# A change to a kernel

A Trainium2 kernel in Tile for eight cores. Each change is traced through the code before it is run; then its result is given, and at the end why.

## The inputs

From the reference program:

~~~python
kernel_name = 'mk_seq_postln_d1_jaxref_r8_49287e'
~~~

The reference program's inputs, by name, type and shape, before any split over the cores:

~~~text
L0_attn_hidden_states: bfloat16 [4, 512, 256]
L0_attn_w_qkv: bfloat16 [768, 256]
L0_attn_w_o: bfloat16 [256, 256]
L0_ffn_router_w: bfloat16 [256, 16]
L0_ffn_W1: bfloat16 [16, 256, 512]
L0_ffn_W2: bfloat16 [16, 512, 256]
~~~

## The kernel

This version passes the check below.

~~~python
import concourse.bass as bass
from concourse import mybir
AF = mybir.ActivationFunctionType
OP = mybir.AluOpType
BF = mybir.dt.bfloat16
F32 = mybir.dt.float32
AX = mybir.AxisListType
NH, NE, CAP, EPS = 16, 16, 64, 1e-5
def input_shard_spec():
    return {"L0_attn_hidden_states": (("core_a", "core_b"), None, None)}
def kernel(tc, ins, outs):
    nc = tc.nc
    x = ins["L0_attn_hidden_states"]
    wqkv, wo, rw = ins["L0_attn_w_qkv"], ins["L0_attn_w_o"], ins["L0_ffn_router_w"]
    W1, W2 = ins["L0_ffn_W1"], ins["L0_ffn_W2"]
    out = outs[0]
    import numpy as np
    mtab = np.zeros((2, 128, 2), np.float32)
    mtab[0, :, 1] = 1.0
    mtab[1, :, 0] = 1.0
    mdram = nc.inline_tensor(mtab, name="slot5_owner")
    PS = bass.MemoryType.PSUM
    from contextlib import ExitStack
    es = ExitStack()
    cst = es.enter_context(tc.tile_pool(name="cst", bufs=1))
    big = es.enter_context(tc.tile_pool(name="big", bufs=1))
    wk = es.enter_context(tc.tile_pool(name="wk", bufs=2))
    wq_sb = big.tile([128, 6, 256], BF, name="wq_sb")
    wq_v = wqkv.rearrange("(b p) h -> p b h", p=128)
    x_sb = big.tile([128, 4, 256], BF, name="x_sb")
    msk = cst.tile([128, 2], F32, name="msk")
    w1_sb = big.tile([128, NE, 2, 512], BF, name="w1_sb")
    w2_sb = big.tile([128, NE, 4, 256], BF, name="w2_sb")
    wo_sb = big.tile([128, 2, 256], BF, name="wo_sb")
    raug = cst.tile([128, 2, 17], BF, name="raug")
    nc.sync.dma_start(out=x_sb[:], in_=x[0].rearrange("(b p) h -> p b h", p=128))
    nc.scalar.dma_start(out=wq_sb[:, 0:4], in_=wq_v[:, 0:4])
    nc.sync.dma_start(out=wq_sb[:, 4:6], in_=wq_v[:, 4:6])
    nc.sync.dma_start(out=wo_sb[:], in_=wo.rearrange("(b p) h -> p b h", p=128))
    nc.sync.dma_start(out=raug[:, :, 0:16], in_=rw.rearrange("(b p) e -> p b e", p=128))
    for e0, e1 in ((0, 4), (4, 8), (8, 12), (12, 16)):
        nc.sync.dma_start(out=w1_sb[:, e0:e1], in_=W1[e0:e1].rearrange("e (b p) f -> p e b f", p=128))
    hs = nc.sync.partition_id() % 2
    nc.sync.dma_start(out=msk[:], in_=mdram[bass.ds(hs, 1), :, :].rearrange("o p c -> (o p) c"))
    for e0, e1 in ((0, 4), (4, 8), (8, 12), (12, 14), (14, 16)):
        nc.sync.dma_start(out=w2_sb[:, e0:e1], in_=W2[e0:e1].rearrange("e (b p) f -> p e b f", p=128))
    hv = nc.vector.partition_id() % 2
    ha = nc.scalar.partition_id() % 2
    hp_ = nc.tensor.partition_id() % 2
    nc.scalar.preload_act_table(AF.Exp)
    warm = cst.tile([128, 512], BF, name="warm")
    nc.vector.memset(warm[:], 0.0)
    ident = cst.tile([128, 128], BF, name="ident")
    nc.gpsimd.memset(ident[:], 1.0)
    nc.gpsimd.affine_select(out=ident[:], in_=ident[:], compare_op=OP.is_equal, fill=0.0, base=0,
                            pattern=[[-1, 128]], channel_multiplier=1)
    hmask = cst.tile([128, 8], F32, name="hmask")
    nc.gpsimd.memset(hmask[:], 0.25)
    nc.gpsimd.affine_select(out=hmask[:], in_=hmask[:], compare_op=OP.is_ge, fill=0.0, base=0,
                            pattern=[[-16, 8]], channel_multiplier=1)
    nc.gpsimd.affine_select(out=hmask[:], in_=hmask[:], compare_op=OP.is_ge, fill=0.0, base=15,
                            pattern=[[16, 8]], channel_multiplier=-1)
    causal = cst.tile([128, 128], BF, name="causal")
    nc.gpsimd.memset(causal[:], 1.0)
    nc.gpsimd.affine_select(out=causal[:], in_=causal[:], compare_op=OP.is_ge, fill=0.0, base=0,
                            pattern=[[1, 128]], channel_multiplier=-1)
    v_sb = big.tile([128, 4, NH, 17], BF, name="v_sb")
    nc.gpsimd.memset(v_sb[:, :, :, 16:17], 1.0)
    below = cst.tile([128, 128], BF, name="below")
    nc.gpsimd.memset(below[:], 1.0)
    nc.gpsimd.affine_select(out=below[:], in_=below[:], compare_op=OP.is_gt, fill=0.0, base=0,
                            pattern=[[1, 128]], channel_multiplier=-1)
    ones = cst.tile([128, 128], BF, name="ones")
    nc.gpsimd.memset(ones[:], 1.0)
    mhalf = cst.tile([128, 1], F32, name="mhalf")
    nc.gpsimd.memset(mhalf[:], -0.5)
    nc.gpsimd.memset(raug[:, :, 16:17], 1.0 / 256)
    slotno = cst.tile([128, CAP, NE], BF, name="slotno")
    nc.gpsimd.iota(slotno[:], pattern=[[1, CAP], [0, NE]], base=-256, channel_multiplier=0,
                   allow_small_or_imprecise_dtypes=True)
    wT = big.tile([128, 2, 768], BF, name="wT")
    xT = big.tile([128, 4, 2, 128], BF, name="xT")
    woM = big.tile([128, 2, 273], BF, name="woM")
    qm = big.tile([128, 2, 8, 256], BF, name="qm")
    qs = big.tile([128, 2, 256], BF, name="qs")
    kT = big.tile([128, 2, 512], BF, name="kT")
    v5 = big.tile([128, 2, NH * 17], BF, name="v5")
    csum = cst.tile([128, 16], F32, name="csum")
    at = big.tile([128, 2, 256], BF, name="at")
    atT = big.tile([128, 2, 2, 128], BF, name="atT")
    x1h = big.tile([128, 2, 256], BF, name="x1h")
    sel = big.tile([128, 2, CAP, NE], BF, name="sel")
    selw = big.tile([128, 2, CAP, NE], BF, name="selw")
    selT = big.tile([128, 2, 8, 128], BF, name="selT")
    xsT = big.tile([128, 2, NE, CAP], BF, name="xsT")
    hT = big.tile([128, NE, 4, CAP], BF, name="hT")
    y_sb = big.tile([128, 8, 256], BF, name="y_sb")
    fin = [big.tile([128, 256], BF, name=f"fin{a}") for a in range(2)]
    every = [big.tile([128, 8, 256], BF, name=f"every{a}") for a in range(2)]
    top = cst.tile([128, 2, NE], BF, name="top")
    ET = mybir.EngineType
    es.enter_context(tc.manual_schedule(engines={ET.PE, ET.Activation, ET.DVE, ET.Pool, ET.SP}))
    ps = es.enter_context(tc.tile_pool(name="ps", bufs=2, space=PS, reuse_waits="tile"))
    def bank(dt=F32, tag="m"):
        return ps.tile([128, 512 if dt == F32 else 1024], dt, name=tag, tag=tag)
    def double(dt=F32):
        return ps.tile([128, 1024 if dt == F32 else 2048], dt, name="sc", tag="sc")
    vcopy = nc.vector.tensor_copy
    acopy = nc.scalar.copy
    spare = bank(tag="o")
    def busy(n, cols=512):
        for _ in range(n):
            nc.tensor.matmul(spare[:, 0:cols], lhsT=warm[:, 0:128], rhs=warm[:, 0:cols])
    busy(6)
    o_ps = [ps.tile([128, NH, 17], F32, name="o", tag="o") for i in range(2)]
    def chunks(ap):
        return ap.rearrange("p d (b c) -> p d b c", c=128)
    def transposes(tv, src, blks):
        tv = tv.rearrange("p (d b c) -> p d b c", d=2, b=len(blks))
        for i, b in enumerate(blks):
            for d in range(2):
                nc.tensor.transpose(tv[:, d, i, :], src[:, b, d * 128:(d + 1) * 128], ident[:])
        return tv
    tx = double(BF)
    for b in range(4):
        for d in range(2):
            c0 = (b * 2 + d) * 128
            nc.tensor.transpose(tx[:, c0:c0 + 128], x_sb[:, b, d * 128:(d + 1) * 128], ident[:])
    def slot(eng, s, off):
        eng(xT[:, s].rearrange("p d c -> p (d c)"), tx[:, bass.ds(off, 256)])
    slot(vcopy, 0, hv * 256)
    slot(vcopy, 1, 768 - hv * 256)
    slot(acopy, 2, 256 - ha * 256)
    slot(acopy, 3, 512 - ha * 512)
    tw = double(BF)
    vcopy(chunks(wT[:])[:, :, 0:3:2], transposes(tw[:, 0:512], wq_sb, [0, 2]))
    acopy(chunks(wT[:])[:, :, 1:4:2], transposes(tw[:, 1024:1536], wq_sb, [1, 3]))
    def project(t):
        qk = double()
        for d in range(2):
            nc.tensor.matmul(qk[:, 0:256], lhsT=wT[:, d, t * 128:(t + 1) * 128], rhs=xT[:, 0:2, d, :],
                             start=(d == 0), stop=(d == 1))
        for s0 in (0, 2):
            for d in range(2):
                nc.tensor.matmul(qk[:, 512 + s0 * 128:768 + s0 * 128],
                                 lhsT=wT[:, d, 256 + t * 128:256 + (t + 1) * 128], rhs=xT[:, s0:s0 + 2, d, :],
                                 start=(d == 0), stop=(d == 1))
        return qk
    def heads(t, js, eng):
        for j in js:
            eng.tensor_scalar(out=qm[:, t, j, :], in0=qs[:, t, :], scalar1=hmask[:, j:j + 1], scalar2=None,
                              op0=OP.mult)
    KB = {"AA": 0, "BA": 0, "BB": 128, "BC": 256, "55": 384}
    VB = {"AA": 0, "BA": 0, "BB": 1, "BC": 2}
    units = [("AA", 0), ("55", 0), ("AA", 1), ("55", 1), ("BB", 0), ("BA", 0), ("BC", 0), ("BB", 1), ("BA", 1),
             ("BC", 1)]
    started = [False, False]
    scs, pts = {}, {}
    def scores(u):
        kind, t = units[u]
        sc = scs[u] = double()
        q0 = 128 - hp_ * 128 if kind == "55" else 0 if kind == "AA" else 128
        for g in range(2):
            nc.tensor.matmul(sc[:, g * 512:(g + 1) * 512], lhsT=kT[:, t, KB[kind]:KB[kind] + 128],
                             rhs=qm[:, t, 4 * g:4 * g + 4, bass.ds(q0, 128)])
    def expo(u, pieces=1):
        pt = pts[u] = wk.tile([128, 8, 128], BF, name="pt", bufs=4)
        pf = pt[:].rearrange("p j c -> p (j c)")
        n = 1024 // pieces
        for i in range(pieces):
            r = nc.scalar.activation(pf[:, i * n:(i + 1) * n], scs[u][:, i * n:(i + 1) * n], AF.Exp)
        return r
    def mask(u, eng):
        pt = pts[u]
        eng.tensor_tensor(out=pt[:], in0=pt[:], in1=causal[:, None, :].to_broadcast([128, 8, 128]), op=OP.mult)
    def pv(u, tiles=(0, 1)):
        kind, t = units[u]
        for a in tiles:
            if kind != "55" and a != (kind[0] == "B"):
                continue
            for j in range(8):
                hh = t * 8 + j
                v = v5[:, a, hh * 17:hh * 17 + 17] if kind == "55" else v_sb[:, VB[kind], hh, :]
                nc.tensor.matmul(o_ps[a][:, hh, :], lhsT=pts[u][:, j, :], rhs=v, start=not started[a],
                                 stop=(u == 3 + 6 * a), skip_group_check=True)
                started[a] = True
    qk0 = project(0)
    vcopy(qs[:, 0, :], qk0[:, 0:256])
    acopy(kT[:, 0, 0:256], qk0[:, 512:768])
    heads(0, range(4), nc.vector)
    acopy(kT[:, 0, 256:512], qk0[:, 768:1024])
    qk1 = project(1)
    heads(0, range(4, 8), nc.vector)
    tv = transposes(bank(BF)[:, 0:512], wq_sb, [4, 5])
    acopy(chunks(wT[:])[:, :, 4:6], tv)
    scores(0)
    expo(0, 2)
    mask(0, nc.gpsimd)
    vcopy(qs[:, 1, :], qk1[:, 0:256])
    vps = []
    for g in range(2):
        v_ps = bank()
        vps.append(v_ps)
        for i in range(2):
            for d in range(2):
                nc.tensor.matmul(v_ps[:, i * 256:(i + 1) * 256], lhsT=xT[:, 2 * g + i, d, :],
                                 rhs=wT[:, d, 512:768], start=(d == 0), stop=(d == 1))
    scores(1)
    expo(1)
    acopy(kT[:, 1, :], qk1[:, 512:1024])
    heads(1, range(4), nc.vector)
    heads(1, range(4, 8), nc.vector)
    for g in range(2):
        vcopy(v_sb[:, 2 * g:2 * g + 2, :, 0:16], vps[g][:].rearrange("p (b h c) -> p b h c", b=2, h=NH))
    for i in range(2):
        nc.vector.tensor_scalar(out=v5[:, i, :], in0=v_sb[:, 3].rearrange("p h c -> p (h c)"),
                                scalar1=msk[:, i:i + 1], scalar2=None, op0=OP.mult)
    scores(2)
    expo(2)
    mask(2, nc.gpsimd)
    pv(0)
    scores(3)
    expo(3)
    pv(1)
    tv = transposes(bank(BF)[:, 0:512], wo_sb, [0, 1])
    vcopy(chunks(woM[:, :, 0:256]), tv)
    m_ps = bank()
    for t in range(2):
        for o in range(2):
            nc.tensor.matmul(m_ps[:, t * 17:(t + 1) * 17], lhsT=wo_sb[:, o, t * 128:(t + 1) * 128],
                             rhs=raug[:, o, :], start=(o == 0), stop=(o == 1))
    for o in range(2):
        nc.tensor.matmul(m_ps[:, 64:80], lhsT=ones[:], rhs=raug[:, o, 0:16], start=(o == 0), stop=(o == 1))
    vcopy(woM[:, :, 256:273], m_ps[:, 0:34].rearrange("p (t c) -> p t c", t=2))
    vcopy(csum[:], m_ps[:, 64:80])
    def stats(src):
        st = wk.tile([128, 6], F32, name="st")
        nc.vector.bn_stats(st[:], src)
        mv = wk.tile([128, 2], F32, name="mv")
        nc.vector.bn_aggr(mv[:], st[:])
        ve = wk.tile([128, 1], F32, name="ve")
        nc.vector.tensor_scalar_add(ve[:], mv[:, 1:2], EPS)
        rstd = wk.tile([128, 1], F32, name="rstd", bufs=4)
        nc.gpsimd.tensor_tensor(out=rstd[:], in0=ve[:], in1=mhalf[:], op=OP.pow)
        return mv, rstd
    def shift(mv, rstd):
        nb = wk.tile([128, 1], F32, name="nb", bufs=4)
        nc.vector.scalar_tensor_tensor(out=nb[:], in0=mv[:, 0:1], scalar=-1.0, in1=rstd[:], op0=OP.mult, op1=OP.mult)
        return nb
    def attn_out(a, t):
        rec = wk.tile([128, 8, 1], F32, name="rec")
        nc.vector.reciprocal(rec[:], o_ps[a][:, t * 8:t * 8 + 8, 16:17])
        nc.vector.tensor_tensor(out=at[:, a, t * 128:(t + 1) * 128].rearrange("p (h c) -> p h c", h=8),
                                in0=o_ps[a][:, t * 8:t * 8 + 8, 0:16], in1=rec[:].to_broadcast([128, 8, 16]),
                                op=OP.mult)
    def attn_turn(a, t):
        tp = bank(BF)
        nc.tensor.transpose(tp[:, 0:128], at[:, a, t * 128:(t + 1) * 128], ident[:])
        vcopy(atT[:, a, t, :], tp[:, 0:128])
    def base(a):
        mm = bank()
        blk = 3 - hp_ if a else hp_
        nc.tensor.matmul(mm[:, 0:256], lhsT=ident[:], rhs=x_sb[:, bass.ds(blk, 1), :], start=True, stop=False,
                         skip_group_check=True)
        for d in range(2):
            nc.tensor.matmul(mm[:, 256:273], lhsT=xT[:, a, d, :], rhs=raug[:, d, :], start=False, stop=False,
                             skip_group_check=True)
        return mm
    def oproj(a, t, mm):
        nc.tensor.matmul(mm[:, 0:273], lhsT=atT[:, a, t, :], rhs=woM[:, t, :], start=False, stop=(t == 1),
                         skip_group_check=True)
    def route(a, mm):
        st = wk.tile([128, 6], F32, name="st")
        lg = wk.tile([128, NE], F32, name="lg")
        v8 = wk.tile([128, 8], F32, name="v8")
        nc.vector.scalar_tensor_tensor(out=lg[:], in0=csum[:], scalar=mm[:, 272:273], in1=mm[:, 256:272],
                                       op0=OP.mult, op1=OP.subtract, reverse1=True)
        nc.vector.max(v8[:], lg[:])
        nc.vector.tensor_scalar(out=top[:, a, :], in0=lg[:], scalar1=v8[:, 1:2], scalar2=None, op0=OP.is_ge)
        rp = bank()
        nc.tensor.matmul(rp[:, 0:16], lhsT=below[:], rhs=top[:, a, :], start=True, stop=(a == 0))
        if a:
            nc.tensor.matmul(rp[:, 0:16], lhsT=ones[:], rhs=top[:, 0, :], start=False, stop=True)
        mv, rstd = stats(mm[:, 0:256])
        rr = wk.tile([128, NE], BF, name="rr")
        nc.vector.scalar_tensor_tensor(out=rr[:], in0=top[:, a, :], scalar=-256.0, in1=rp[:, 0:16],
                                       op0=OP.mult, op1=OP.add)
        return dict(lg=lg, v8=v8, rstd=rstd, mv=mv, rr=rr)
    def select(a, st, g):
        e = slice(g * 8, g * 8 + 8)
        nc.vector.tensor_tensor(out=sel[:, a, :, e], in0=slotno[:, :, e],
                                in1=st["rr"][:, None, e].to_broadcast([128, CAP, 8]), op=OP.is_equal)
    def normed(a, mm, st, eng):
        if eng is nc.scalar:
            nb = shift(st["mv"], st["rstd"])
            nc.scalar.activation(x1h[:, a, :], mm[:, 0:256], AF.Identity, bias=nb[:], scale=st["rstd"][:])
        else:
            nc.vector.tensor_scalar(out=x1h[:, a, :], in0=mm[:, 0:256], scalar1=st["mv"][:, 0:1],
                                    scalar2=st["rstd"][:], op0=OP.subtract, op1=OP.mult)
    def weigh(a, st):
        g = wk.tile([128, 2], F32, name="g")
        v8, lg = st["v8"], st["lg"]
        nc.vector.tensor_tensor(out=g[:, 0:1], in0=v8[:, 0:1], in1=v8[:, 1:2], op=OP.subtract)
        nc.vector.tensor_tensor(out=g[:, 0:1], in0=g[:, 0:1], in1=st["rstd"][:], op=OP.mult)
        nc.scalar.activation(g[:, 0:1], g[:, 0:1], AF.Tanh, scale=0.5)
        nc.vector.tensor_scalar(out=g[:, 1:2], in0=g[:, 0:1], scalar1=-0.5, scalar2=0.5, op0=OP.mult, op1=OP.add)
        wt = wk.tile([128, NE], F32, name="wt")
        nc.vector.tensor_scalar(out=wt[:], in0=lg[:], scalar1=v8[:, 0:1], scalar2=g[:, 0:1],
                                op0=OP.is_ge, op1=OP.mult)
        wb = wk.tile([128, NE], BF, name="wb")
        nc.vector.scalar_tensor_tensor(out=wb[:], in0=top[:, a, :], scalar=g[:, 1:2], in1=wt[:],
                                       op0=OP.mult, op1=OP.add)
        nc.vector.tensor_tensor(out=selw[:, a], in0=sel[:, a], in1=wb[:, None, :].to_broadcast([128, CAP, NE]),
                                op=OP.mult)
    def turn(a):
        tp = bank(BF)
        for pr in range(8):
            for i in range(2):
                nc.tensor.transpose(tp[i * 64:(i + 1) * 64, pr * 128:(pr + 1) * 128], selw[:, a, :, 2 * pr + i],
                                    ident[:])
        vcopy(selT[:, a].rearrange("p q t -> p (q t)"), tp[:])
    scores(4)
    pv(2)
    pv(3)
    expo(4)
    mmA = base(0)
    attn_out(0, 0)
    mask(4, nc.vector)
    attn_turn(0, 0)
    attn_out(0, 1)
    scores(5)
    attn_turn(0, 1)
    oproj(0, 0, mmA)
    oproj(0, 1, mmA)
    pv(4)
    expo(5)
    stA = route(0, mmA)
    scores(6)
    pv(5)
    expo(6)
    select(0, stA, 0)
    select(0, stA, 1)
    normed(0, mmA, stA, nc.vector)
    scores(7)
    expo(7)
    pv(6)
    mask(7, nc.vector)
    attn_out(1, 0)
    scores(8)
    expo(8)
    mmB = base(1)
    attn_turn(1, 0)
    oproj(1, 0, mmB)
    pv(7)
    weigh(0, stA)
    scores(9)
    expo(9)
    nc.scalar.preload_act_table(AF.Silu)
    pv(8)
    pv(9)
    spare2 = spare
    attn_out(1, 1)
    gp = [double() for g in range(2)]
    def gather(g, a):
        for d in range(2):
            nc.tensor.matmul(gp[g][:, d * 512:(d + 1) * 512], lhsT=x1h[:, a, d * 128:(d + 1) * 128],
                             rhs=sel[:, a, :, 8 * g:8 * g + 8].rearrange("p c e -> p e c"),
                             start=(a == 0), stop=(a == 1))
    attn_turn(1, 1)
    oproj(1, 1, mmB)
    gather(0, 0)
    gather(1, 0)
    stB = route(1, mmB)
    select(1, stB, 0)
    normed(1, mmB, stB, nc.scalar)
    select(1, stB, 1)
    for g in range(2):
        gather(g, 1)
        for d in range(2):
            (acopy if d == 0 else vcopy)(xsT[:, d, 8 * g:8 * g + 8, :].rearrange("p e c -> p (e c)"),
                                         gp[g][:, d * 512:(d + 1) * 512])
        if g == 0:
            weigh(1, stB)
    def up(pp):
        hp = double()
        for i in range(4):
            e = pp * 4 + i
            for f in range(4):
                c0 = (i * 4 + f) * CAP
                for d in range(2):
                    nc.tensor.matmul(hp[:, c0:c0 + CAP], lhsT=w1_sb[:, e, d, f * 128:(f + 1) * 128],
                                     rhs=xsT[:, d, e, :], start=(d == 0), stop=(d == 1))
            if i % 2:
                nc.scalar.activation(hT[:, e - 1:e + 1].rearrange("p e f c -> p (e f c)"),
                                     hp[:, (i - 1) * 256:(i + 1) * 256], AF.Silu)
    def down(pp):
        yp = bank(tag="o")
        for q in range(2):
            pr = pp * 2 + q
            for f in range(4):
                for i in range(2):
                    nc.tensor.matmul(yp[i * 64:(i + 1) * 64, q * 256:(q + 1) * 256],
                                     lhsT=hT[:, pr * 2 + i, f, :], rhs=w2_sb[:, pr * 2 + i, f, :],
                                     start=(f == 0), stop=(f == 3), skip_group_check=True)
            (vcopy if q else acopy)(y_sb[:, pr, :], yp[:, q * 256:(q + 1) * 256])
    for pp in range(4):
        up(pp)
    turn(0)
    turn(1)
    for pp in range(4):
        down(pp)
    cp = double()
    for a in range(2):
        cv = cp[:, a * 512:a * 512 + 256]
        nc.tensor.matmul(cv, lhsT=ident[:], rhs=x1h[:, a, :], start=True, stop=False)
        for pr in range(8):
            nc.tensor.matmul(cv, lhsT=selT[:, a, pr, :], rhs=y_sb[:, pr, :], start=False, stop=(pr == 7))
    s0 = stats(cp[:, 0:256])
    s1 = stats(cp[:, 512:768])
    nb = shift(*s1)
    nc.scalar.activation(fin[1][:], cp[:, 512:768], AF.Identity, bias=nb[:], scale=s1[1][:])
    nc.vector.tensor_scalar(out=fin[0][:], in0=cp[:, 0:256], scalar1=s0[0][:, 0:1], scalar2=s0[1][:],
                            op0=OP.subtract, op1=OP.mult)
    with tc.collective(replica_groups=[list(range(8))], shared_outs=[e[:] for e in every], sems=2) as cc:
        for a in range(2):
            n = cc.remote_dma_broadcast_einops(every[a][:], fin[a][:], remote_sem=cc.sems[a], repeat="R p f -> S p R f")
        for a in range(2):
            cc.wait_inc(cc.sems[a], n, acquire=[every[a][:]])
    for a in range(2):
        ev = every[a][:].rearrange("p (b h) f -> p b h f", h=2)
        for hh in range(2):
            blk = hh if a == 0 else 3 - hh
            eng = nc.sync if hh == 0 else nc.scalar
            eng.dma_start(out=out[:, blk * 128:(blk + 1) * 128, :].rearrange("b p f -> p b f"), in_=ev[:, :, hh, :])
    es.close()
~~~

## The check

Each version is built for the chip and then run in the instruction-level simulator with its race detector on. The run must end, and the outputs must be finite and agree with the reference within bounds. A version can fail by a data race, a semaphore race, a deadlock, NaN or inf, wrong values, a read of memory that it has not written, or a refusal by the build. The simulator fills memory that was never written with NaN and refuses most reads of bytes that still belong to an earlier tile. Tile gives a tile its slot at its first write; tiles of one tag take their slots in the order in which the code first writes them, while other ready work may be reordered; a deadlock over slots is found when the kernel is built. The race detector takes semaphore waits and drains, with what follows from them, as order. Queue order serves between TensorE's matmuls and transposes, except in the row-tile case below; on another engine it does not order a compute instruction's write after an earlier compute instruction's read, whatever the distance. It also counts as data races, when nothing orders them, two engines on one PSUM bank and 32-partition quadrant, reads included; two matmuls from different row tiles of one tiling mode into one bank and quadrant; and two Pool instructions in which different Q7 cores both read or both write the same 16 partitions, the cores being counted from each operand's start partition. A wait on an engine's compute instruction covers its earlier compute instructions. Most reads of SBUF or PSUM bytes last written under another tensor's name are refused, padding included.

## Change 1, to the kernel above

~~~diff
--- before.py
+++ after.py
@@ -14,11 +14,6 @@
     wqkv, wo, rw = ins["L0_attn_w_qkv"], ins["L0_attn_w_o"], ins["L0_ffn_router_w"]
     W1, W2 = ins["L0_ffn_W1"], ins["L0_ffn_W2"]
     out = outs[0]
-    import numpy as np
-    mtab = np.zeros((2, 128, 2), np.float32)
-    mtab[0, :, 1] = 1.0
-    mtab[1, :, 0] = 1.0
-    mdram = nc.inline_tensor(mtab, name="slot5_owner")
     PS = bass.MemoryType.PSUM
     from contextlib import ExitStack
     es = ExitStack()
@@ -40,8 +35,6 @@
     nc.sync.dma_start(out=raug[:, :, 0:16], in_=rw.rearrange("(b p) e -> p b e", p=128))
     for e0, e1 in ((0, 4), (4, 8), (8, 12), (12, 16)):
         nc.sync.dma_start(out=w1_sb[:, e0:e1], in_=W1[e0:e1].rearrange("e (b p) f -> p e b f", p=128))
-    hs = nc.sync.partition_id() % 2
-    nc.sync.dma_start(out=msk[:], in_=mdram[bass.ds(hs, 1), :, :].rearrange("o p c -> (o p) c"))
     for e0, e1 in ((0, 4), (4, 8), (8, 12), (12, 14), (14, 16)):
         nc.sync.dma_start(out=w2_sb[:, e0:e1], in_=W2[e0:e1].rearrange("e (b p) f -> p e b f", p=128))
     hv = nc.vector.partition_id() % 2
@@ -50,6 +43,11 @@
     nc.scalar.preload_act_table(AF.Exp)
     warm = cst.tile([128, 512], BF, name="warm")
     nc.vector.memset(warm[:], 0.0)
+    par = cst.tile([128, 2], F32, name="par")
+    nc.vector.memset(par[:, 0:1], 0.0)
+    nc.vector.memset(par[:, 1:2], 1.0)
+    nc.vector.tensor_copy(msk[:, 0:1], par[:, bass.ds(hv, 1)])
+    nc.vector.tensor_copy(msk[:, 1:2], par[:, bass.ds(1 - hv, 1)])
     ident = cst.tile([128, 128], BF, name="ident")
     nc.gpsimd.memset(ident[:], 1.0)
     nc.gpsimd.affine_select(out=ident[:], in_=ident[:], compare_op=OP.is_equal, fill=0.0, base=0,
@@ -64,6 +62,10 @@
     nc.gpsimd.memset(causal[:], 1.0)
     nc.gpsimd.affine_select(out=causal[:], in_=causal[:], compare_op=OP.is_ge, fill=0.0, base=0,
                             pattern=[[1, 128]], channel_multiplier=-1)
+    cbias = cst.tile([128, 4, 128], BF, name="cbias")
+    nc.gpsimd.memset(cbias[:], 0.0)
+    nc.gpsimd.affine_select(out=cbias[:], in_=cbias[:], compare_op=OP.is_ge, fill=-1e30, base=0,
+                            pattern=[[0, 4], [1, 128]], channel_multiplier=-1)
     v_sb = big.tile([128, 4, NH, 17], BF, name="v_sb")
     nc.gpsimd.memset(v_sb[:, :, :, 16:17], 1.0)
     below = cst.tile([128, 128], BF, name="below")
@@ -100,7 +102,8 @@
     top = cst.tile([128, 2, NE], BF, name="top")
     ET = mybir.EngineType
     es.enter_context(tc.manual_schedule(engines={ET.PE, ET.Activation, ET.DVE, ET.Pool, ET.SP}))
-    ps = es.enter_context(tc.tile_pool(name="ps", bufs=2, space=PS, reuse_waits="tile"))
+    ps_es = ExitStack()
+    ps = ps_es.enter_context(tc.tile_pool(name="ps", bufs=2, space=PS, reuse_waits="tile"))
     def bank(dt=F32, tag="m"):
         return ps.tile([128, 512 if dt == F32 else 1024], dt, name=tag, tag=tag)
     def double(dt=F32):
@@ -112,6 +115,7 @@
         for _ in range(n):
             nc.tensor.matmul(spare[:, 0:cols], lhsT=warm[:, 0:128], rhs=warm[:, 0:cols])
     busy(6)
+    spare_bf = bank(BF, tag="o")
     o_ps = [ps.tile([128, NH, 17], F32, name="o", tag="o") for i in range(2)]
     def chunks(ap):
         return ap.rearrange("p d (b c) -> p d b c", c=128)
@@ -158,18 +162,27 @@
     scs, pts = {}, {}
     def scores(u):
         kind, t = units[u]
-        sc = scs[u] = double()
+        if u == 0:
+            h0, h1 = bank(), bank()
+            scs[u] = [h0[:], h1[:]]
+            halves = scs[u]
+        else:
+            sc = double()
+            scs[u] = [sc[:]]
+            halves = [sc[:, 0:512], sc[:, 512:1024]]
         q0 = 128 - hp_ * 128 if kind == "55" else 0 if kind == "AA" else 128
         for g in range(2):
-            nc.tensor.matmul(sc[:, g * 512:(g + 1) * 512], lhsT=kT[:, t, KB[kind]:KB[kind] + 128],
-                             rhs=qm[:, t, 4 * g:4 * g + 4, bass.ds(q0, 128)])
-    def expo(u, pieces=1):
+            nc.tensor.matmul(halves[g], lhsT=kT[:, t, KB[kind]:KB[kind] + 128],
+                             rhs=qm[:, t, 4 * g:4 * g + 4, bass.ds(q0, 128)], start=True, stop=(kind != "AA"))
+            if kind == "AA":
+                nc.tensor.matmul(halves[g], lhsT=ident[:], rhs=cbias[:].rearrange("p j c -> p (j c)"),
+                                 start=False, stop=True)
+    def expo(u):
         pt = pts[u] = wk.tile([128, 8, 128], BF, name="pt", bufs=4)
         pf = pt[:].rearrange("p j c -> p (j c)")
-        n = 1024 // pieces
-        for i in range(pieces):
-            r = nc.scalar.activation(pf[:, i * n:(i + 1) * n], scs[u][:, i * n:(i + 1) * n], AF.Exp)
-        return r
+        n = 1024 // len(scs[u])
+        for i, piece in enumerate(scs[u]):
+            nc.scalar.activation(pf[:, i * n:(i + 1) * n], piece, AF.Exp)
     def mask(u, eng):
         pt = pts[u]
         eng.tensor_tensor(out=pt[:], in0=pt[:], in1=causal[:, None, :].to_broadcast([128, 8, 128]), op=OP.mult)
@@ -186,17 +199,25 @@
                 started[a] = True
     qk0 = project(0)
     vcopy(qs[:, 0, :], qk0[:, 0:256])
+    def ahead(t, j, qk):
+        nc.scalar.mul(qm[:, t, j, :], qk[:, 0:256], hmask[:, j:j + 1])
+    ahead(0, 4, qk0)
+    ahead(0, 5, qk0)
+    heads(0, range(4), nc.vector)
     acopy(kT[:, 0, 0:256], qk0[:, 512:768])
-    heads(0, range(4), nc.vector)
+    qk1 = project(1)
+    ahead(0, 6, qk0)
+    ahead(0, 7, qk0)
+    scores(0)
     acopy(kT[:, 0, 256:512], qk0[:, 768:1024])
-    qk1 = project(1)
-    heads(0, range(4, 8), nc.vector)
-    tv = transposes(bank(BF)[:, 0:512], wq_sb, [4, 5])
-    acopy(chunks(wT[:])[:, :, 4:6], tv)
-    scores(0)
-    expo(0, 2)
-    mask(0, nc.gpsimd)
+    tv = transposes(spare_bf[:, 0:512], wq_sb, [4, 5])
+    expo(0)
+    vcopy(chunks(wT[:])[:, :, 4:6], tv)
     vcopy(qs[:, 1, :], qk1[:, 0:256])
+    scores(1)
+    expo(1)
+    acopy(kT[:, 1, :], qk1[:, 512:1024])
+    heads(1, range(8), nc.vector)
     vps = []
     for g in range(2):
         v_ps = bank()
@@ -205,19 +226,13 @@
             for d in range(2):
                 nc.tensor.matmul(v_ps[:, i * 256:(i + 1) * 256], lhsT=xT[:, 2 * g + i, d, :],
                                  rhs=wT[:, d, 512:768], start=(d == 0), stop=(d == 1))
-    scores(1)
-    expo(1)
-    acopy(kT[:, 1, :], qk1[:, 512:1024])
-    heads(1, range(4), nc.vector)
-    heads(1, range(4, 8), nc.vector)
+    scores(2)
+    expo(2)
     for g in range(2):
         vcopy(v_sb[:, 2 * g:2 * g + 2, :, 0:16], vps[g][:].rearrange("p (b h c) -> p b h c", b=2, h=NH))
     for i in range(2):
         nc.vector.tensor_scalar(out=v5[:, i, :], in0=v_sb[:, 3].rearrange("p h c -> p (h c)"),
                                 scalar1=msk[:, i:i + 1], scalar2=None, op0=OP.mult)
-    scores(2)
-    expo(2)
-    mask(2, nc.gpsimd)
     pv(0)
     scores(3)
     expo(3)
@@ -238,9 +253,9 @@
         nc.vector.bn_stats(st[:], src)
         mv = wk.tile([128, 2], F32, name="mv")
         nc.vector.bn_aggr(mv[:], st[:])
+        rstd = wk.tile([128, 1], F32, name="rstd", bufs=4)
         ve = wk.tile([128, 1], F32, name="ve")
         nc.vector.tensor_scalar_add(ve[:], mv[:, 1:2], EPS)
-        rstd = wk.tile([128, 1], F32, name="rstd", bufs=4)
         nc.gpsimd.tensor_tensor(out=rstd[:], in0=ve[:], in1=mhalf[:], op=OP.pow)
         return mv, rstd
     def shift(mv, rstd):
@@ -270,18 +285,17 @@
         nc.tensor.matmul(mm[:, 0:273], lhsT=atT[:, a, t, :], rhs=woM[:, t, :], start=False, stop=(t == 1),
                          skip_group_check=True)
     def route(a, mm):
-        st = wk.tile([128, 6], F32, name="st")
         lg = wk.tile([128, NE], F32, name="lg")
         v8 = wk.tile([128, 8], F32, name="v8")
+        mv, rstd = stats(mm[:, 0:256])
         nc.vector.scalar_tensor_tensor(out=lg[:], in0=csum[:], scalar=mm[:, 272:273], in1=mm[:, 256:272],
                                        op0=OP.mult, op1=OP.subtract, reverse1=True)
         nc.vector.max(v8[:], lg[:])
         nc.vector.tensor_scalar(out=top[:, a, :], in0=lg[:], scalar1=v8[:, 1:2], scalar2=None, op0=OP.is_ge)
         rp = bank()
-        nc.tensor.matmul(rp[:, 0:16], lhsT=below[:], rhs=top[:, a, :], start=True, stop=(a == 0))
         if a:
-            nc.tensor.matmul(rp[:, 0:16], lhsT=ones[:], rhs=top[:, 0, :], start=False, stop=True)
-        mv, rstd = stats(mm[:, 0:256])
+            nc.tensor.matmul(rp[:, 0:16], lhsT=ones[:], rhs=top[:, 0, :], start=True, stop=False)
+        nc.tensor.matmul(rp[:, 0:16], lhsT=below[:], rhs=top[:, a, :], start=(a == 0), stop=True)
         rr = wk.tile([128, NE], BF, name="rr")
         nc.vector.scalar_tensor_tensor(out=rr[:], in0=top[:, a, :], scalar=-256.0, in1=rp[:, 0:16],
                                        op0=OP.mult, op1=OP.add)
@@ -312,8 +326,7 @@
                                        op0=OP.mult, op1=OP.add)
         nc.vector.tensor_tensor(out=selw[:, a], in0=sel[:, a], in1=wb[:, None, :].to_broadcast([128, CAP, NE]),
                                 op=OP.mult)
-    def turn(a):
-        tp = bank(BF)
+    def turn(a, tp):
         for pr in range(8):
             for i in range(2):
                 nc.tensor.transpose(tp[i * 64:(i + 1) * 64, pr * 128:(pr + 1) * 128], selw[:, a, :, 2 * pr + i],
@@ -358,8 +371,8 @@
     nc.scalar.preload_act_table(AF.Silu)
     pv(8)
     pv(9)
-    spare2 = spare
     attn_out(1, 1)
+    spare = bank(tag="o")
     gp = [double() for g in range(2)]
     def gather(g, a):
         for d in range(2):
@@ -367,60 +380,58 @@
                              rhs=sel[:, a, :, 8 * g:8 * g + 8].rearrange("p c e -> p e c"),
                              start=(a == 0), stop=(a == 1))
     attn_turn(1, 1)
+    gather(0, 0)
     oproj(1, 1, mmB)
-    gather(0, 0)
     gather(1, 0)
+    busy(1)
     stB = route(1, mmB)
+    turn(0, bank(BF))
     select(1, stB, 0)
     normed(1, mmB, stB, nc.scalar)
     select(1, stB, 1)
+    busy(4)
     for g in range(2):
         gather(g, 1)
         for d in range(2):
             (acopy if d == 0 else vcopy)(xsT[:, d, 8 * g:8 * g + 8, :].rearrange("p e c -> p (e c)"),
                                          gp[g][:, d * 512:(d + 1) * 512])
-        if g == 0:
-            weigh(1, stB)
-    def up(pp):
-        hp = double()
-        for i in range(4):
-            e = pp * 4 + i
+    weigh(1, stB)
+    ps_es.close()
+    ps = es.enter_context(tc.tile_pool(name="ps2", bufs=8, space=PS, reuse_waits="tile"))
+    def up(pr):
+        hp = bank(tag="b")
+        for i in range(2):
+            e = pr * 2 + i
             for f in range(4):
                 c0 = (i * 4 + f) * CAP
                 for d in range(2):
                     nc.tensor.matmul(hp[:, c0:c0 + CAP], lhsT=w1_sb[:, e, d, f * 128:(f + 1) * 128],
                                      rhs=xsT[:, d, e, :], start=(d == 0), stop=(d == 1))
-            if i % 2:
-                nc.scalar.activation(hT[:, e - 1:e + 1].rearrange("p e f c -> p (e f c)"),
-                                     hp[:, (i - 1) * 256:(i + 1) * 256], AF.Silu)
-    def down(pp):
-        yp = bank(tag="o")
-        for q in range(2):
-            pr = pp * 2 + q
-            for f in range(4):
-                for i in range(2):
-                    nc.tensor.matmul(yp[i * 64:(i + 1) * 64, q * 256:(q + 1) * 256],
-                                     lhsT=hT[:, pr * 2 + i, f, :], rhs=w2_sb[:, pr * 2 + i, f, :],
-                                     start=(f == 0), stop=(f == 3), skip_group_check=True)
-            (vcopy if q else acopy)(y_sb[:, pr, :], yp[:, q * 256:(q + 1) * 256])
-    for pp in range(4):
-        up(pp)
-    turn(0)
-    turn(1)
-    for pp in range(4):
-        down(pp)
-    cp = double()
+        nc.scalar.activation(hT[:, 2 * pr:2 * pr + 2].rearrange("p e f c -> p (e f c)"), hp[:], AF.Silu)
+    def down(pr):
+        yp = bank(tag="b")
+        for f in range(4):
+            for i in range(2):
+                nc.tensor.matmul(yp[i * 64:(i + 1) * 64, 0:256],
+                                 lhsT=hT[:, pr * 2 + i, f, :], rhs=w2_sb[:, pr * 2 + i, f, :],
+                                 start=(f == 0), stop=(f == 3), skip_group_check=True)
+        (vcopy if pr % 2 else acopy)(y_sb[:, pr, :], yp[:, 0:256])
+    for pr in range(8):
+        up(pr)
+    turn(1, bank(BF, tag="b"))
+    for pr in range(8):
+        down(pr)
+    cps = []
     for a in range(2):
-        cv = cp[:, a * 512:a * 512 + 256]
-        nc.tensor.matmul(cv, lhsT=ident[:], rhs=x1h[:, a, :], start=True, stop=False)
+        cp = bank(tag="b")
+        cps.append(cp)
+        nc.tensor.matmul(cp[:, 0:256], lhsT=ident[:], rhs=x1h[:, a, :], start=True, stop=False)
         for pr in range(8):
-            nc.tensor.matmul(cv, lhsT=selT[:, a, pr, :], rhs=y_sb[:, pr, :], start=False, stop=(pr == 7))
-    s0 = stats(cp[:, 0:256])
-    s1 = stats(cp[:, 512:768])
-    nb = shift(*s1)
-    nc.scalar.activation(fin[1][:], cp[:, 512:768], AF.Identity, bias=nb[:], scale=s1[1][:])
-    nc.vector.tensor_scalar(out=fin[0][:], in0=cp[:, 0:256], scalar1=s0[0][:, 0:1], scalar2=s0[1][:],
-                            op0=OP.subtract, op1=OP.mult)
+            nc.tensor.matmul(cp[:, 0:256], lhsT=selT[:, a, pr, :], rhs=y_sb[:, pr, :], start=False, stop=(pr == 7))
+    ss = [stats(cps[a][:, 0:256]) for a in range(2)]
+    for a in range(2):
+        nb = shift(*ss[a])
+        nc.scalar.activation(fin[a][:], cps[a][:, 0:256], AF.Identity, bias=nb[:], scale=ss[a][1][:])
     with tc.collective(replica_groups=[list(range(8))], shared_outs=[e[:] for e in every], sems=2) as cc:
         for a in range(2):
             n = cc.remote_dma_broadcast_einops(every[a][:], fin[a][:], remote_sem=cc.sems[a], repeat="R p f -> S p R f")
~~~

### Trace

1. The diff in order.
 - The inline table `mdram` and its DMA go. `par` [128,2] F32 is added, with two copies into `msk`.
 - `cbias` [128,4,128] BF is added on Pool.
 - The PSUM pool moves to `ps_es`. `spare_bf` joins tag "o".
 - `scores` puts unit 0 into two "m" banks and adds a bias matmul for AA. `expo` runs over pieces, and the Pool masks of units 0 and 2 go.
 - `ahead` builds `qm` heads 4 to 7 on ScalarE, and the prologue is reordered.
 - `stats`, `route` and `turn` are reordered. A second `spare` appears, with `busy(1)` and `busy(4)`.
 - Pool "ps2" with 8 banks of tag "b" replaces "ps". `up` and `down` go by pair, and `cp` splits into two banks.

2. `msk`. The old table gave hs=0 → (0,1) and hs=1 → (1,0). With `par` = (0,1), `par[:, bass.ds(hv, 1)]` gives column 0 = hv, and `bass.ds(1 - hv, 1)` gives column 1 = 1-hv: the same values. `hv` is assigned above these lines, and both memsets come first in the code. The read-after-write on VectorE is an ordinary tile dependency. No other line uses `hs` or `np`.

3. `cbias`. The predicate is q - p >= 0 and the fill is -1e30 where q < p, repeated over 4 heads. Score tiles carry keys on partitions (`lhsT=kT`) and queries on the free axis, so this is `causal`'s triangle. `lhsT=ident[:]` gives out = cbias, 512 columns, one bank. The first matmul has start=True, the second start=False, stop=True, into the same half, so it adds. Could 0 × -1e30 make NaN? It is finite, so the sum is score - 1e30. Exp of that is in the saturation range and gives 0. The BB masks (units 4 and 7) remain, and 55, BA and BC had none.

4. PSUM slots, old pool: sc 2×2 banks, m 2, o 2, in all 8.
 - sc: tx s0, tw s1, qk0 s0, qk1 s1, scores(1) s0, scores(2) s1, scores(3) s0. scores(1) needs qk0's last reader, `acopy(kT[:, 0, 256:512], qk0[:, 768:1024])`, which is on ACT before `expo(0)`.
 - scores(2) needs `vcopy(qs[:, 1, :]...)` and `acopy(kT[:, 1, :]...)`; the latter follows `expo(1)` on ACT, whose scores(1) precedes on PE. No cycle.
 - m: h0, h1, v_ps0, v_ps1, then the wo transposes and m_ps. v_ps0 waits for `expo(0)`, which waits only for scores(0).
 - o: spare, spare_bf, o_ps0, o_ps1. First writes come in that order: `busy(6)`, `transposes(spare_bf...)`, then pv(0) and pv(1). o_ps1 waits for the vcopy of `wT`, issued on DVE long before.

5. Engine queues in the prologue.
 - ACT: ahead 4, 5, kT low, ahead 6, 7, kT high, expo 0, expo 1, kT1, expo 2.
 - DVE: qs0, heads 0..3, wT[4:6], qs1, heads of t=1, v_sb copies, v5.
 - PE: project 0, project 1, scores 0, transposes, scores 1, v_ps, scores 2, pv 0.
 scores(0) reads `kT[:, 0, 0:128]` and all eight `qm` heads. Four come from DVE and four from ACT, all ahead of expo(0). scores(1) reads kT 384:512, written by the high copy. scores(2) needs heads of t=1, which need only qs1. All proceed.

6. `ahead`: `nc.scalar.mul(qm..., qk[:, 0:256], hmask[:, j:j + 1])`. Is a [128,1] multiplier legal on ScalarE? The Trainium skill's ScalarE page gives scale as an immediate or a per-partition pointer, so the engine can do it; the builder's signature is unseen. The value is q × 0.25 or 0, which equals the bf16 `qs` path exactly, 0.25 being a power of two. DVE's read of qk0 for `qs` and ACT's read share a bank. Reads too collide on one bank and quadrant, but Tile's bank tracker orders any such pair of engines within one tensor, which closes it.

7. `stats`/`route`. The `rstd` tile() call moving before `ve` changes no first write. The removed `st` in `route` was never written. For a=1, rp begins with `ones` (start=True) and ends with `below`; for a=0 `below` has start=True, stop=True. The sums are the same. mv has two slots: A, B, then ss[0] and ss[1] after both normed reads. rstd has four for four uses.

8. `turn(0, bank(BF))` stands before `normed(1, mmB, ...)`. Tag m then holds mmB in one slot and rpB in the other. turn(0) takes rpB's after the `rr` op, which precedes the selT vcopy on DVE. mmB is held until normed on ACT, which is not needed by turn(0). `selw[:, 0]` came from weigh(0) earlier. No cycle.

9. The new `spare`. `busy` is a closure over kernel's variable, so it now writes the third-generation o tile. `busy(1)` takes o_ps0's slot, last read in attn_out(0, 1). Nothing reads it afterwards. gather(0,0) before oproj(1,1) touches other banks, and x1h[0] and sel[0] are already produced.

10. Pool switch. `ps_es.close()` follows every use of old tiles, and ps was the innermost pool then open, so the stack order holds. `bank` sees the rebound `ps`; `double` is not called later. Could up(0) overwrite a bank that `gp` or mmB still feeds to a reader? A new tile on old bytes must wait for those releases, which Tile's slot tracking supplies. How a closed pool hands over its waits is not printed, so a little doubt stays. 8 × 2 KiB fills PSUM exactly.

11. `up`: c0 = (i·4+f)·64, from 0 to 448, so all 512 columns of `hp[:]` are written before Silu; pr=0 covers e 0,1, pr=4 e 8,9, pr=7 e 14,15. Each d=0/d=1 pair completes before the next start=True, so cleared bits lose nothing. `down`: i=0 and i=1 lie on quadrants 0-1 and 2-3, so interleaved starts are independent. The tile count is 8 + 1 + 8 + 2 = 19 over 8 slots. turn(1) waits for the first Silu, and each later one for an earlier evacuation ahead in its queue.

12. Tail: cps[a][:, 0:256] is wholly written and read. Both outputs use bias = -mean·rstd and scale = rstd on ScalarE, which equals the old (x-mean)·rstd. SBUF grows by about 1 KiB against far larger headroom.

13. Nothing found breaks. The riskiest new access is the first "ps2" write over old "ps" banks, ordered by the release of the old tiles, each last read before `ps_es.close()` in the code. The next is the pointer multiplier of `nc.scalar.mul`. The forecast is a pass.

Verdict before the run: it passes the check (chance of passing: 82 in 100).

### Result

The version passed the check.

## Why change 1 passed

A near version read memory that it had not written, or went out of bounds:

~~~text
concourse.bass_interp.WorkerFailure: Worker process crashed during simulation: 1 (exit code 1), 2 (exit code 1), 3 (exit code 1), 4 (exit code 1), 5 (exit code 1), 6 (exit code 1), 7 (exit code 1), 8 (exit code 1)
Worker 1 raised RuntimeError: Attempt to read data for sbuf tensor qm_168 (id: 27) accessed memory that's partially uninitialized
(The other workers' errors are in this exception's `raised`, and on stderr.)
~~~

From that version to this one:

~~~diff
--- before.py
+++ after.py
@@ -207,7 +207,7 @@
     acopy(kT[:, 0, 0:256], qk0[:, 512:768])
     qk1 = project(1)
-    scores(0)
     ahead(0, 6, qk0)
     ahead(0, 7, qk0)
+    scores(0)
     acopy(kT[:, 0, 256:512], qk0[:, 768:1024])
     tv = transposes(spare_bf[:, 0:512], wq_sb, [4, 5])
~~~

The near version fails at `scores(0)`. Its g = 0 matmul reads `qm` heads 0 to 3 of t = 0, and its g = 1 matmul reads heads 4 to 7. Four writes come from `heads(0, range(4), nc.vector)` and four from `ahead(0, 4, qk0)`, `ahead(0, 5, qk0)`, `ahead(0, 6, qk0)` and `ahead(0, 7, qk0)`. In this version all of them stand before `scores(0)` in the code. Tile therefore sees eight writes followed by reads, and PE waits for them.

The near version has `scores(0)` ahead of the calls for heads 6 and 7. Nothing had written those two slices, so for them the read had no producer to wait for; the two later writes could only be ordered after it. The simulator reports `qm_168` "partially uninitialized". The message names the tensor but not the instruction; by the code it is the g = 1 matmul, the only reader of heads 6 and 7 that stands before their writes.

The deciding rule comes from the message (written bytes must exist before a read) and from code order, by which dependencies are traced. In the kernel before the change, `heads(0, range(4, 8), nc.vector)` stood before `scores(0)` and protected the same read.

On a chip. No chip run of this version is shown, and a pass in the simulator leaves that open.

The trace in hindsight. The forecast was right. Step 5 bears on it most: it names the eight `qm` heads read by `scores(0)`, four from VectorE and four from ScalarE, and lists both queues correctly. It places the writers "all ahead of expo(0)", which is true, but it does not test the nearer point, their place before `scores(0)` in the code, and step 13 ranks other accesses as riskiest. The pass settles two open doubts for the build and the simulator: the per-partition multiplier of `nc.scalar.mul` in step 6, and the handover from the closed pool to "ps2" in step 10. Step 10 rested on builder behaviour that is not printed.

To carry over. When the writes of one tile are split over two engines and interleaved with other work, list the slices the first reader takes and check that the code issues every writer before that reader. A writer placed after the reader in the code gives it nothing to wait for.
